# A change to a kernel

A Trainium2 kernel in raw Bass. Each change is traced through the code before it is run; then its result is given, and at the end why.

## The inputs

From the reference program:

~~~python
kernel_name = 'mk_recurrent_d1_jaxref_r8_d03f1b'
_drawn_inputs = setup_inputs
def setup_inputs(seed: int=0):
    np.random.seed(seed)
    _w = jnp.asarray
    def _L0_attn_setup():
        import jax, jax.numpy as jnp
        import numpy as np
        B, SQ, H = (2, 256, 256)
        NH = 16
        HN = H // NH
        key = jax.random.key(seed)
        ks = jax.random.split(key, 6)
        query = jax.random.normal(ks[0], (B, SQ, H), dtype=jnp.float32)
        k_in = jax.random.normal(ks[1], (B, SQ, H), dtype=jnp.float32)
        v_in = jax.random.normal(ks[2], (B, SQ, H), dtype=jnp.float32)
        Wqkv = jax.random.normal(ks[3], (3 * H, H), dtype=jnp.float32) * (1.0 / np.sqrt(H))
        Wproj = jax.random.normal(ks[4], (H, H), dtype=jnp.float32) * (1.0 / np.sqrt(H))
        bproj = jnp.zeros((H,), dtype=jnp.float32)
        return {'query': query, 'key': k_in, 'value': v_in, 'Wqkv': Wqkv, 'Wproj': Wproj, 'bproj': bproj}
    _L0_attn_in = _L0_attn_setup()
    def _L0_ffn_setup():
        import jax, jax.numpy as jnp
        import numpy as np
        L, N, E, H, K = (256, 8, 256, 1024, 8)
        key = jax.random.key(seed)
        ks = jax.random.split(key, 6)
        return {'x': jax.random.normal(ks[0], (L, N, E), dtype=jnp.float32), 'proj1': jax.random.normal(ks[1], (H, E), dtype=jnp.float32) * 0.02, 'proj1_bias': jax.random.normal(ks[2], (H,), dtype=jnp.float32) * 0.02, 'proj2': jax.random.normal(ks[3], (E, H), dtype=jnp.float32) * 0.02, 'proj2_bias': jax.random.normal(ks[4], (E,), dtype=jnp.float32) * 0.02, 'gate_w': jax.random.normal(ks[5], (E, K), dtype=jnp.float32)}
    _L0_ffn_in = _L0_ffn_setup()
    _d = {'L0_attn_query': _L0_attn_in['query'], 'L0_attn_key': _L0_attn_in['key'], 'L0_attn_value': _L0_attn_in['value'], 'L0_attn_Wqkv': _L0_attn_in['Wqkv'], 'L0_attn_Wproj': _L0_attn_in['Wproj'], 'L0_attn_bproj': _L0_attn_in['bproj'], 'L0_ffn_proj1': _L0_ffn_in['proj1'], 'L0_ffn_proj1_bias': _L0_ffn_in['proj1_bias'], 'L0_ffn_proj2': _L0_ffn_in['proj2'], 'L0_ffn_proj2_bias': _L0_ffn_in['proj2_bias'], 'L0_ffn_gate_w': _L0_ffn_in['gate_w']}
    _x0 = _d['L0_attn_query']
    _d['L0_attn_query'] = jax.random.normal(jax.random.fold_in(jax.random.key(seed), 1), (4, 256, 256), dtype=_x0.dtype)
    del _x0
    return _d
def setup_inputs(seed=0):
    import zlib
    import numpy as np
    out = dict(_drawn_inputs(seed))
    spreads = {'L0_attn_bproj': (0.0, 2.0)}
    factors = {'L0_attn_Wqkv': 6.253,
     'L0_attn_Wproj': 6.218,
     'L0_ffn_proj1': 5.661,
     'L0_ffn_proj1_bias': 8.0,
     'L0_ffn_proj2': 4.859,
     'L0_ffn_proj2_bias': 8.0}
    for name, (base, spread) in spreads.items():
        noise = np.random.default_rng([zlib.crc32(name.encode()), seed]).standard_normal(out[name].shape)
        drawn = base * np.exp(spread * noise) if base else spread * noise
        out[name] = jnp.asarray(drawn.astype(out[name].dtype))
    for name, factor in factors.items():
        out[name] = (out[name] * factor).astype(out[name].dtype)
    return out
~~~

## The kernel

This version passes the check below. Parts that the changes do not touch are left out, as marked.

~~~python
import concourse.bass as bass
from concourse import mybir
from contextlib import ExitStack
B, SQ, E = 4, 256, 256
NH, HN = 16, 16
F = 1024
P = 128
TOK = B * SQ
TT = TOK // P
HALF = TOK // 2
KC = E // P
FC = F // P
EPS = 1e-5
SCALE = HN ** -0.5
HP = NH // 2
GROUPS = B * 4
STK = 48
STM = STK + 2
WARM = 5
EARLY = TT // 2
ON_POOL = (2, 3, 4, 5, 6)
BY_ACT = (4, 6)
VW = HN + 1
TOGETHER = [(0, 1, 2), (3, 4, 5), (6, 7, 8), (9,), (10, 11)]
SPOTS = {("F2", 4): (6, 0), ("F2", 5): (7, 0), ("F2", 6): (6, 0), ("F2", 7): (7, 0),
# ... lines 26 to 30 left out
BESIDE = {("PV", 1): ("PV", 0), ("PV", 4): ("PV", 3), ("PV", 7): ("PV", 6), ("PV", 11): ("PV", 10),
          ("PJ", 1): ("PJ", 0), ("PJ", 3): ("PJ", 2)}
LAST = GROUPS - B
CHUNKS = (0, 2, 1, 3)
PAIRS = ([(j, b) for half in range(2) for j in range(2) for b in (2 * half, 2 * half + 1)]
         + [(j, b) for j in range(2, 4) for b in range(B)])
def build_order():
# ... lines 38 to 43 left out
    ffn = [("F2", u, part) for u in range(TT) for part in range(4)]
    filler = [("F1", n) for n in range(FC)] + [("V", 1, p) for p in range(2)]
    filler += ffn[:4 * TT // 2] + [("F1", n) for n in range(FC, 2 * FC)]
    units = [("S", w) for w in range(2 * GROUPS)]
    for ahead in (4, 2, 3, 3, 4, 4, 4, 3, 2, 3, 2):
        order += [filler.pop(0) for _ in range(ahead)] + [units.pop(0) for _ in range(min(3, len(units)))]
    assert not filler and not units
    for j in range(HP // 2):
        order.insert(order.index(("S", 2 * PAIRS.index((j, B - 1)) + 1)) + 1, ("MT", j))
    def st(n):
        return [("ST", w) for w in range(3 * n, min(3 * n + 3, 2 * GROUPS))]
    def f2(u, *parts):
        return [("F2", u, part) for part in parts]
    def pv(*groups):
        return [("PV", g) for g in groups]
    def pj(*tiles):
        return [("PJ", u, kc) for u in tiles for kc in range(KC)]
    def fin(*tiles):
        return [("FIN", u) for u in tiles]
# ... lines 63 to 68 left out
def layer_kernel(nc, x, wqkv, w1, b1, w2, b2, wp, bp, out):
    f32, f32r = mybir.dt.float32, mybir.dt.float32r
    ALU, ACT, AX = mybir.AluOpType, mybir.ActivationFunctionType, mybir.AxisListType
    order = build_order()
    def steps(*kinds):
        return [s for s in order if s[0] in kinds]
    ctx = ExitStack()
    with ctx:
        def sem(name):
            return ctx.enter_context(nc.semaphore(name))
        slab = 53184
        arena = ctx.enter_context(nc.sbuf_tensor("arena", [P, slab], f32))
        base = nc.sbuf_base - slab * 4
        used = [0]
        def at(name, shape, dtype, where=None):
            size = 4
            for n in shape[1:]:
                size *= n
            if where is None:
                where = used[0]
                used[0] += (size + 31) // 32 * 32
                assert used[0] <= slab * 4, (name, used[0])
            return nc.alloc_sbuf_tensor_at(name, shape, dtype, offset=base + where)
        KB = 1024
        hT_at = used[0]
        hTh = at("hTh", [P, FC, HALF], f32r)
        hTl_at = used[0]
        hTl = at("hTl", [P, FC, HALF], f32r)
        hG = at("hG", [P, FC, HALF], f32, hTl_at)
        xs = at("xs", [P, TT, E], f32, hT_at)
        stage_at = used[0]
        stage = at("stage", [P, 2, 4, 2, HALF], f32r)
        PT = at("PT", [P, 4, 2, 2, SQ], f32, stage_at)
        ctxn = at("ctxn", [P, KC, SQ], f32, stage_at + 16 * KB)
# ... lines 103 to 105 left out
        cTh = at("cTh", [P, 2, KC, SQ], f32r, stage_at + 24 * KB)
        cTl = at("cTl", [P, 2, KC, SQ], f32r, stage_at + 28 * KB)
        qs = at("qs", [P, HP, TOK], f32r)
        ks = at("ks", [P, HP, TOK], f32r)
        xTh_at = used[0]
        xTh = at("xTh", [P, KC, TOK], f32r)
        xTl_at = used[0]
        xTl = at("xTl", [P, KC, TOK], f32r)
        xb = at("xb", [P, TT, E], f32, xTh_at)
        fin = at("fin", [P, 4, E], f32, xTl_at)
        bg = at("bg", [P, 2, E], f32, xTl_at + 4 * KB)
        ctxT_last = at("ctxT_last", [P, KC, SQ], f32, xTl_at + 6 * KB)
        w1h_at = used[0]
        w1h = at("w1h", [P, KC, F], f32r)
        PT_more = at("PT_more", [P, 2, 2, 2, SQ], f32, w1h_at)
        w1l_at = used[0]
        w1l = at("w1l", [P, KC, F], f32r)
        w1_raw = at("w1_raw", [P, KC, F], f32, w1l_at)
        PT_last = at("PT_last", [P, 2, 2, 2, SQ], f32, w1l_at)
        w2_at = used[0]
        w2s = at("w2s", [P, FC, 2, E], f32r)
        w2_in_place = at("w2_in_place", [P, FC, 2, E], f32, w2_at)
        wps = at("wps", [P, KC, E], f32)
        wq_at = used[0]
        wqh = at("wqh", [P, 3, KC, E], f32r)
        wql_at = used[0]
        wql = at("wql", [P, 3, KC, E], f32r)
        wqkv_raw = at("wqkv_raw", [P, 3, KC, E], f32, hTl_at)
        gate = at("gate", [P, TT, E], f32, wq_at)
        yh = at("yh", [P, 2, E], f32, wq_at + 8 * KB)
        th = at("th", [P, 2, E], f32, wq_at + 10 * KB)
        VA = at("VA", [P, TT, NH, VW], f32)
        ident = at("ident", [P, P], f32)
        ones = at("ones", [2, SQ], f32)
        warm = at("warm", [P, HALF // 2], f32, stage_at + 28 * KB)
        cd = at("cd", [P, 3, SQ], f32)
        b1s = at("b1s", [P, FC], f32)
        b2s = at("b2s", [P, E], f32)
        bps = at("bps", [P, E], f32)
        stats = at("stats", [P, TT, 6], f32)
        mv = at("mv", [P, TT, 2], f32)
        veps = at("veps", [P, TT], f32)
        mhalf = at("mhalf", [P, TT], f32)
        rstd = at("rstd", [P, TT], f32)
        negm = at("negm", [P, HP // 2, 2, 2, B, 2], f32)
        mt = at("mt", [P, HP // 2, 32], f32)
        mm = at("mm", [P, HP // 2, 2, 32], f32r)
        rc = at("rc", [P, 3, SQ // 32], f32)
        bank = ctx.enter_context(nc.psum_tensor("bank", [P, 8, HALF], f32))
        x_in = [sem(f"x_in{b}") for b in range(B)]
        wqkv_in = [sem(f"wqkv_in{c}") for c in range(3)]
        w1_in, w2_in, wp_in, bias_in = (sem(n) for n in ("w1_in", "w2_in", "wp_in", "bias_in"))
        x_again = sem("x_again")
        stored = [sem(f"stored{u}") for u in range(TT)]
        ident_set, ident_ready, ones_ready, va_ones, mhalf_set = (
            sem(n) for n in ("ident_set", "ident_ready", "ones_ready", "va_ones", "mhalf_set"))
        wqk_hi, wqk_lo, wv_hi, wv_lo, w1_hi, w1_lo, w2_hi, w2_lo = (
            sem(n) for n in ("wqk_hi", "wqk_lo", "wv_hi", "wv_lo", "w1_hi", "w1_lo", "w2_hi", "w2_lo"))
        stats_done, mv_done, veps_done, rstd_done, xn_done = (
            sem(n) for n in ("stats_done", "mv_done", "veps_done", "rstd_done", "xn_done"))
        xt_made, xt_hi, xt_lo = sem("xt_made"), sem("xt_hi"), sem("xt_lo")
        qk_made, qk_hi, qk_lo = sem("qk_made"), sem("qk_hi"), sem("qk_lo")
        v_made, v_out, f1_made, gelu_done = sem("v_made"), sem("v_out"), sem("f1_made"), sem("gelu_done")
        h_hi, h_lo, warm_set = sem("h_hi"), sem("h_lo"), sem("warm_set")
        stacked = [[sem(f"stacked{h}{q}") for q in range(2)] for h in range(2)]
        ones_rows = sem("ones_rows")
        s_made, max_done, st_made, exp_done = sem("s_made"), sem("max_done"), sem("st_made"), sem("exp_done")
        mt_done, m_hi, m_lo = sem("mt_done"), sem("m_hi"), sem("m_lo")
        m_rows = [sem(f"m_rows{j}") for j in range(HP // 2)]
        pv_made, cd_out, rc_done, norm_done, norm_pool = (
            sem(n) for n in ("pv_made", "cd_out", "rc_done", "norm_done", "norm_pool"))
        turned, ct_hi, ct_lo, wp_hi, wp_lo = (sem(n) for n in ("turned", "ct_hi", "ct_lo", "wp_hi", "wp_lo"))
        f2_made, f2_out, b2_half, yh_side, yh_done, yh_part, yh_pool, th_done, gate_done, gate_part, gate_pool, bg_done, xb_done = (
            sem(n) for n in ("f2_made", "f2_out", "b2_half", "yh_side", "yh_done", "yh_part", "yh_pool", "th_done",
                              "gate_done", "gate_part",
                              "gate_pool", "bg_done", "xb_done"))
        pj_made, gated, fin_done, fin_pool = sem("pj_made"), sem("gated"), sem("fin_done"), sem("fin_pool")
        first_f1 = order.index(("F1", 0))
        def banks():
            home, free, taken, turn, count = {}, {}, {}, 0, {}
            for n, s in enumerate(order):
                kind = s[0]
                if kind in ("MT", "GATE", "TURN", "FIN", "KEEP"):
                    continue
                if kind == "QA":
                    home[s] = (4 + s[1],)
                    continue
                if kind == "F2" and s[1] < EARLY and s[2] > 0:
                    continue
                late = s[:2] in SPOTS
                if kind == "XT":
                    home[s] = (2 * (s[1] % 2), 2 * (s[1] % 2) + 1)
                elif kind == "S":
                    home[s] = (2 * (s[1] % 3), 2 * (s[1] % 3) + 1)
                elif kind == "ST":
                    home[s] = (2 * ((s[1] + 2) % 3), 2 * ((s[1] + 2) % 3) + 1)
                elif late:
                    home[s] = (SPOTS[s[:2]][0],)
                else:
                    home[s] = (4 + turn % 4,) if n < first_f1 else (6 + turn % 2,)
                    turn += 1
                beside = BESIDE.get(s[:2])
                free[s] = list(dict.fromkeys(w for k in home[s] for who, w in taken.get(k, ()) if who != beside))
                whole = not late or kind == "PV" or s[2] == (KC - 1 if kind == "PJ" else 3)
                if whole:
                    count[kind] = count.get(kind, 0) + 1
                done = {"XT": xt_lo, "QK": qk_lo, "V": v_out, "F1": gelu_done, "F2": yh_done if late else f2_out,
                        "S": max_done, "ST": exp_done, "PV": cd_out, "PJ": gated}[kind]
                for k in home[s]:
                    taken[k] = [e for e in taken.get(k, ()) if e[0] == beside]
                    if whole:
                        value = count[kind] * (KC if kind == "XT" else 1) - (EARLY if kind == "F2" and late else 0)
                        taken[k].append((s[:2], (done, value)))
            return home, free
        home, free = banks()
        def bank_of(*s):
            return bank[:, home[s][0], :]
        def spot(kind, n):
            k, half = SPOTS[kind, n]
            return bank[:, k, half * E:(half + 1) * E]
        def exp_of(w):
            place = w % 8
            return PT[:, place] if place < 4 else PT_more[:, place - 4] if place < 6 else PT_last[:, place - 6]
        def sums_of(u):
            return gate[:, EARLY + 2 * (u % 2):EARLY + 2 * (u % 2) + 2]
        def scores_of(*s):
            return bank[:, home[s][0]:home[s][0] + 2, :].rearrange("p a (q c) -> p a q c", q=2)
        def ctx_of(j):
            return ctxT_last if j == HP // 2 - 1 else ctxT
        def quarter(w, c, q):
            return w[:, c].rearrange("p k (q g r) -> p k q g r", q=2, r=4)[:, :, q]
        def as_loaded(c, q):
            return wqkv_raw[:, c].rearrange("p k (g q r) -> p k g q r", q=2, r=4)[:, :, :, q]
        out_t = out.rearrange("(b p t) e -> p b t e", p=P, t=2)
        def store(engine, queue, u):
            if u in ON_POOL:
                engine.wait_ge(fin_pool, ON_POOL.index(u) + 1)
            else:
                engine.wait_ge(fin_done, u + 1 - len([n for n in ON_POOL if n < u]))
            queue.dma_start(out_t[:, u // 2, u % 2, :], fin[:, u % 4, :]).then_inc(stored[u], 16)
        def halves_of(g):
            kc, odd = divmod(g % B, 2)
            return ctxn[:, kc, :].rearrange("p (c r) -> p c r", r=32)[:, :, HN * odd:HN * (odd + 1)]
        def by_rows(n):
            return cd[:, n, :].rearrange("p (c r) -> p c r", r=32)
        block = ctx.enter_context(nc.Block())
        @block.sync
        def _(sp):
# ... lines 254 to 270 left out
            for q in range(2):
                for h in range(2):
                    cols = slice(h * HALF, (h + 1) * HALF)
                    for i, stack, parts in ((q, qs, (0, 0, 1)), (2 + q, ks, (0, 1, 0))):
                        sp.wait_ge(qk_hi, 4 * h + CHUNKS.index(i) + 1)
# ... lines 276 to 283 left out
            for par in range(2):
                sp.dma_start(ks[64 * par + STK:64 * par + STM, :, :].bitcast(f32)
                             .rearrange("p h (b t) -> p (h b) t", t=SQ),
                             ones[0:2, None, :].to_broadcast([2, HP * B, SQ])).then_inc(ones_rows, 16)
            for j in range(HP // 2):
                if j == 2:
                    sp.wait_ge(f1_made, 2 * FC)
                    sp.dma_start(xb[:].rearrange("p (b t) e -> p b (t e)", t=2), x_t).then_inc(x_again, 16)
                sp.wait_ge(m_hi, j + 1)
                sp.wait_ge(m_lo, j + 1)
                for m in range(4):
                    for part in range(2):
                        rows = qs[STK + part:P:64, 2 * j:2 * j + 2, :].rearrange("a h (g t) -> a (h g) t", t=P)
                        sp.dma_start(rows[:, :, 32 * m:32 * m + 32].bitcast(f32),
                                     mm[32 * m:32 * m + 32, j, part, :].bitcast(f32)).then_inc(m_rows[j], 16)
            for u in range(TT):
# ... lines 300 to 304 left out
        def _(pool):
# ... lines 306 to 312 left out
            def rsqrt(b):
                pool.wait_ge(veps_done, b + 1)
                nc.gpsimd.tensor_tensor(rstd[:, 2 * b:2 * b + 2], veps[:, 2 * b:2 * b + 2],
                                        mhalf[:, 2 * b:2 * b + 2], ALU.pow).then_inc(rstd_done, 1)
# ... lines 317 to 331 left out
            for kc in range(KC):
                pool.wait_ge(w1_hi, kc + 1)
                nc.gpsimd.tensor_tensor(w1l[:, kc, :], w1_raw[:, kc, :], w1h[:, kc, :].bitcast(f32),
                                        ALU.subtract).then_inc(w1_lo, 1)
            def early_gate(u):
# ... lines 337 to 348 left out
            def split_maxima(j):
                pool.wait_ge(mt_done, j + 1)
                nc.gpsimd.tensor_copy(mm[:, j, 0, :], mt[:, j, :]).then_inc(m_hi, 1)
                pool.wait_ge(m_hi, j + 1)
                nc.gpsimd.tensor_tensor(mm[:, j, 1, :], mt[:, j, :], mm[:, j, 0, :].bitcast(f32),
                                        ALU.subtract).then_inc(m_lo, 1)
            for n in range(2 * FC):
                if n in (3, 4):
                    pool.wait_ge(w2_hi, n - 2)
                    fs = slice(4 * (n - 3), 4 * (n - 3) + 4)
                    nc.gpsimd.tensor_tensor(w2s[:, fs, 1, :], w2_in_place[:, fs, 1, :], w2s[:, fs, 0, :].bitcast(f32),
                                            ALU.subtract).then_inc(w2_lo, 1)
# ... lines 361 to 376 left out
            def add_bias(u):
                if u < EARLY:
                    pool.wait_ge(gate_pool, u + 1)
                else:
                    pool.wait_ge(gate_done, u - EARLY + 1)
                if u >= 2:
                    pool.wait_ge(xb_done, u - 1)
                nc.gpsimd.tensor_tensor(bg[:, u % 2, :], gate[:, u, :], bps[:], ALU.mult).then_inc(bg_done, 1)
                pool.wait_ge(bg_done, u + 1)
                nc.gpsimd.tensor_tensor(xb[:, u, :], xb[:, u, :], bg[:, u % 2, :], ALU.add).then_inc(xb_done, 1)
            n_gate = 0
            for s in order[order.index(("ST", 0)):]:
                if s[0] == "TURN":
# ... lines 390 to 393 left out
                    nc.gpsimd.tensor_copy(cTh[:, j % 2, kc, :], ctxT[:, kc, :]).then_inc(ct_hi, 1)
                if s[0] == "PV" and s[1] >= LAST:
                    n = s[1] - LAST
                    slot = n % 3
                    pool.wait_ge(rc_done, len(TOGETHER) + n + 1)
                    pool.wait_ge(turned, LAST // 2 - KC + n // 2 + 1)
                    nc.gpsimd.tensor_tensor(halves_of(s[1]), by_rows(slot)[:, :, 0:HN],
                                            rc[:, slot, :, None].to_broadcast([P, SQ // 32, HN]),
                                            ALU.mult).then_inc(norm_pool, 1)
                if s[0] == "FIN" and s[1] in ON_POOL:
                    u = s[1]
                    pool.wait_ge(gated, u + 1)
                    pool.wait_ge(xb_done, u + 1)
                    nc.gpsimd.tensor_tensor(fin[:, u % 4, :], fin[:, u % 4, :], xb[:, u, :], ALU.add).then_inc(fin_pool, 1)
                last = 4 if s == ("ST", 0) else s[1] if s[0] == "F2" and s[2] == 3 else TT if s[0] == "GATE" else 0
                while n_gate < last:
                    add_bias(n_gate)
                    n_gate += 1
        @block.scalar
        def _(act):
            act.wait_ge(warm_set, 1)
            nc.scalar.activation(rc[0:1, 0, 0:1], warm[0:1, 0:1], ACT.Gelu)
            def high_wqk(c):
                act.wait_ge(wqkv_in[c], 16)
                for q in range(2):
                    nc.scalar.activation(quarter(wqh, c, q), as_loaded(c, q), ACT.Copy).then_inc(wqk_hi, 1)
            high_wqk(0)
            n_qk = n_v = n_f1 = late = 0
            for s in order:
                if s[0] == "XT":
                    b = s[1]
                    act.wait_ge(xt_made, b + 1)
                    for kc in range(KC):
                        nc.scalar.activation(xTh[:, kc, b * SQ:(b + 1) * SQ], bank[:, home[("XT", b)][kc], 0:SQ],
                                             ACT.Copy).then_inc(xt_hi, 1)
                    if b == 0:
                        high_wqk(1)
                        act.wait_ge(wqkv_in[2], 16)
                        nc.scalar.activation(wqh[:, 2], wqkv_raw[:, 2], ACT.Copy).then_inc(wv_hi, 1)
                elif s[0] == "QK":
                    h, i = s[1:]
                    act.wait_ge(qk_made, n_qk + 1)
                    nc.scalar.activation(stage[:, h, i, 0, :], bank_of(*s), ACT.Copy,
                                         scale=SCALE if i < 2 else 1.0).then_inc(qk_hi, 1)
                    n_qk += 1
                    if n_qk in (2, 4):
                        act.wait_ge(w1_in, 16)
                        kc = n_qk // 2 - 1
                        nc.scalar.activation(w1h[:, kc, :], w1_raw[:, kc, :], ACT.Copy).then_inc(w1_hi, 1)
                elif s[0] == "V":
                    h, p = s[1:]
                    act.wait_ge(v_made, n_v + 1)
                    tt = 4 * h + 2 * p
                    nc.scalar.activation(VA[:, tt:tt + 2, :, 0:HN],
                                         bank_of(*s).rearrange("p (t n d) -> p t n d", t=2, d=HN),
                                         ACT.Copy).then_inc(v_out, 1)
                    n_v += 1
                elif s[0] == "F1":
                    f = s[1] % FC
                    if n_f1 == 0:
                        act.wait_ge(bias_in, 48)
                        act.wait_ge(xt_made, B)
                    if n_f1 in (3, 4):
                        act.wait_ge(w2_in, 16)
                        fs = slice(4 * (n_f1 - 3), 4 * (n_f1 - 3) + 4)
                        nc.scalar.activation(w2s[:, fs, 0, :], w2_in_place[:, fs, 1, :], ACT.Copy).then_inc(w2_hi, 1)
                    if n_f1 == FC:
                        act.wait_ge(f2_made, TT // 2)
                    if n_f1 == FC + 6:
                        act.wait_ge(wp_in, 128)
                        act.wait_ge(stacked[1][0], 192)
                        act.wait_ge(stacked[1][1], 192)
                        nc.scalar.activation(wph[:], wps[:], ACT.Copy).then_inc(wp_hi, 1)
                    act.wait_ge(f1_made, n_f1 + 1)
                    nc.scalar.activation(hG[:, f, :], bank_of(*s), ACT.Gelu,
                                         bias=b1s[:, f:f + 1]).then_inc(gelu_done, 1)
                    n_f1 += 1
                    act.wait_ge(gelu_done, n_f1)
                    nc.scalar.activation(hTh[:, f, :], hG[:, f, :], ACT.Copy).then_inc(h_hi, 1)
                elif s[0] == "ST":
                    w = s[1]
                    act.wait_ge(st_made, w + 1)
                    if w < 4:
                        act.wait_ge(stacked[0][0], 192)
                        act.wait_ge(stacked[0][1], 192)
                    if 4 <= w < 8:
                        act.wait_ge(f1_made, 2 * FC)
                    if w >= 8:
                        act.wait_ge(pv_made, (w - 8) // 2 + 1)
                    nc.scalar.activation(exp_of(w), scores_of(*s), ACT.Exp).then_inc(exp_done, 1)
                    if late and w % 3 == 2:
                        act.wait_ge(yh_done, late - EARLY + 1)
                        if late >= EARLY + 2:
                            act.wait_ge(gate_done, late - EARLY - 1)
                        else:
                            act.wait_ge(gate_pool, late - 1)
                        nc.scalar.activation(th[:, late % 2, :], yh[:, late % 2, :], ACT.Tanh).then_inc(th_done, 1)
                        late = 0
                elif s[0] == "F2" and s[2] == 3 and s[1] < EARLY:
                    u = s[1]
                    if u == 0:
                        act.wait_ge(v_made, 4)
                    act.wait_ge(f2_made, u + 1)
                    if u >= 2:
                        act.wait_ge(gate_pool, u - 1)
                    nc.scalar.activation(sums_of(u).rearrange("p a e -> p (a e)"), bank_of("F2", u, 0), ACT.Copy,
                                         scale=0.5).then_inc(f2_out, 1)
                    act.wait_ge(yh_pool, u + 1)
                    nc.scalar.activation(th[:, u % 2, :], sums_of(u)[:, 0], ACT.Tanh).then_inc(th_done, 1)
                elif s[0] == "F2" and s[2] == 3:
                    late = s[1]
            for u in BY_ACT:
                store(act, act, u)
        @block.vector
        def _(dve):
            def norm_stats(b):
                dve.wait_ge(x_in[b], 16)
                for t in (2 * b, 2 * b + 1):
                    nc.vector.bn_stats(stats[:, t, :], xs[:, t, :]).then_inc(stats_done, 1)
            def norm_eps(b):
                for t in (2 * b, 2 * b + 1):
                    dve.wait_ge(stats_done, t + 1)
                    nc.vector.bn_aggr(mv[:, t, :], stats[:, t, :]).then_inc(mv_done, 1)
                dve.wait_ge(mv_done, 2 * b + 2)
                nc.vector.tensor_scalar_add(veps[:, 2 * b:2 * b + 2], mv[:, 2 * b:2 * b + 2, 1],
                                            EPS).then_inc(veps_done, 1)
            def norm_apply(b):
                dve.wait_ge(rstd_done, b + 1)
                for t in (2 * b, 2 * b + 1):
                    nc.vector.tensor_scalar(xs[:, t, :], xs[:, t, :], mv[:, t, 0:1], rstd[:, t:t + 1],
                                            ALU.subtract, ALU.mult).then_inc(xn_done, 1)
            def turn_back(g):
                j, kc = g // B, g % B // 2
                if g < LAST:
                    dve.wait_ge(norm_done, g + 1)
                else:
                    dve.wait_ge(norm_pool, g - LAST + 1)
                if 1 <= j < HP // 2 - 1:
                    dve.wait_ge(ct_lo, KC * (j - 1) + kc + 1)
                nc.vector.transpose(ctx_of(j)[:, kc, :], ctxn[:, kc, :]).then_inc(turned, 1)
            def finish_gate(u):
                dve.wait_ge(gate_pool, EARLY)
                dve.wait_ge(yh_done, u - EARLY + 1)
                dve.wait_ge(th_done, u + 1)
                nc.vector.scalar_tensor_tensor(gate[:, u, :], th[:, u % 2, :], 1.0, yh[:, u % 2, :],
                                               ALU.add, ALU.mult).then_inc(gate_done, 1)
# ... lines 540 to 550 left out
            for s in order:
                if s[0] == "XT":
                    b = s[1]
                    cols = slice(b * SQ, (b + 1) * SQ)
                    for kc in range(KC):
                        dve.wait_ge(xt_hi, KC * b + kc + 1)
                        nc.vector.tensor_tensor(xTl[:, kc, cols], bank[:, home[("XT", b)][kc], 0:SQ],
                                                xTh[:, kc, cols].bitcast(f32), ALU.subtract).then_inc(xt_lo, 1)
                    if b == 0:
                        norm_apply(1)
# ... lines 561 to 563 left out
                    if b == 1:
                        norm_apply(2)
                        norm_eps(3)
                elif s[0] == "QK":
                    h, i = s[1:]
                    dve.wait_ge(qk_hi, n_qk + 1)
                    nc.vector.scalar_tensor_tensor(stage[:, h, i, 1, :], bank_of(*s),
                                                   SCALE if i < 2 else 1.0, stage[:, h, i, 0, :].bitcast(f32),
                                                   ALU.mult, ALU.subtract).then_inc(qk_lo, 1)
                    n_qk += 1
                    if n_qk == 1:
                        norm_apply(3)
                elif s == ("F1", 4):
                    dve.wait_ge(bias_in, 48)
                    nc.vector.tensor_scalar(b2s[:], b2s[:], 0.5, None, ALU.mult).then_inc(b2_half, 1)
                elif s[0] == "S":
                    j, b = PAIRS[s[1] // 2]
                    dve.wait_ge(s_made, s[1] + 1)
                    nc.vector.tensor_reduce(negm[:, j, :, s[1] % 2, b, :], scores_of(*s),
                                            axis=AX.X, op=ALU.max, negate=True).then_inc(max_done, 1)
                elif s[0] == "MT":
                    j = s[1]
                    dve.wait_ge(max_done, 2 * (PAIRS.index((j, B - 1)) + 1))
                    nc.vector.transpose(mt[:, j, :], negm[:, j].rearrange("p a h b q -> p (a h b q)")).then_inc(mt_done, 1)
                elif s[0] == "PV" and s[1] >= LAST:
                    n = s[1] - LAST
                    slot = n % 3
# ... lines 591 to 597 left out
                    if n == 2:
                        turn_back(s[1] - 1)
                elif s[0] == "PV" and s[1] in (t[-1] for t in TOGETHER):
                    turn, groups = next((n, t) for n, t in enumerate(TOGETHER) if t[-1] == s[1])
                    if groups[0] == 0:
                        dve.wait_ge(stacked[1][0], 192)
                        dve.wait_ge(stacked[1][1], 192)
                    else:
                        dve.wait_ge(norm_done, groups[0])
                    for n, g in enumerate(groups):
                        dve.wait_ge(pv_made, g + 2 if BESIDE.get(("PV", g + 1)) == ("PV", g) else g + 1)
                        nc.vector.transpose(cd[:, n, :], spot("PV", g)).then_inc(cd_out, 1)
                    tv = cd[:].rearrange("p n (c r) -> p n c r", r=32)
                    dve.wait_ge(cd_out, groups[-1] + 1)
                    nc.vector.reciprocal(rc[:, 0:len(groups)], tv[:, 0:len(groups), :, HN]).then_inc(rc_done, 1)
                    dve.wait_ge(rc_done, turn + 1)
                    for n, g in enumerate(groups):
                        j, b = divmod(g, B)
# ... lines 616 to 621 left out
                        if odd:
                            turn_back(g)
                elif s[0] == "F2" and s[2] == 3 and s[1] >= EARLY:
                    u = s[1]
                    if u == EARLY:
                        dve.wait_ge(b2_half, 1)
                    dve.wait_ge(f2_made, u + 1)
                    if u >= EARLY + 2:
                        dve.wait_ge(gate_done, u - EARLY - 1)
                    else:
                        dve.wait_ge(gate_pool, u - 1)
                    nc.vector.scalar_tensor_tensor(yh[:, u % 2, :], bank_of("F2", u, 0)[:, E:2 * E], 0.5, b2s[:],
                                                   ALU.mult, ALU.add).then_inc(yh_side, 1)
                    dve.wait_ge(yh_side, u - EARLY + 1)
                    nc.vector.scalar_tensor_tensor(yh[:, u % 2, :], bank_of("F2", u, 0)[:, 0:E], 0.5, yh[:, u % 2, :],
                                                   ALU.mult, ALU.add).then_inc(yh_done, 1)
                    if u > EARLY:
                        finish_gate(u - 1)
                elif s[0] == "GATE":
                    finish_gate(TT - 1)
                elif s[0] == "TURN":
                    kc, j = s[1:]
                    dve.wait_ge(ct_hi, KC * j + kc + 1)
                    nc.vector.tensor_tensor(cTl[:, j % 2, kc, :], ctxT[:, kc, :],
                                            cTh[:, j % 2, kc, :].bitcast(f32), ALU.subtract).then_inc(ct_lo, 1)
                elif s[0] == "PJ" and s[2] == KC - 1:
                    u = s[1]
                    dve.wait_ge(pj_made, u + 2 if BESIDE.get(("PJ", u + 1)) == ("PJ", u) else u + 1)
                    if u < EARLY:
                        dve.wait_ge(gate_pool, u + 1)
                    else:
                        dve.wait_ge(gate_done, u - EARLY + 1)
                    if 4 <= u < TT - 1:
                        dve.wait_ge(stored[u - 4], 16)
                    nc.vector.tensor_tensor(fin[:, u % 4, :] if u < TT - 1 else spot("PJ", u), spot("PJ", u),
                                            gate[:, u, :], ALU.mult).then_inc(gated, 1)
                    if u == 4:
                        turn_back(GROUPS - 1)
                elif s[0] == "FIN" and s[1] not in ON_POOL:
                    u = s[1]
                    dve.wait_ge(gated, u + 1)
                    dve.wait_ge(xb_done, u + 1)
                    if u == TT - 1:
                        dve.wait_ge(stored[u - 4], 16)
                    nc.vector.tensor_tensor(fin[:, u % 4, :], fin[:, u % 4, :] if u < TT - 1 else spot("PJ", u),
                                            xb[:, u, :], ALU.add).then_inc(fin_done, 1)
        @block.tensor
        def _(pe):
            def product(dst, lhs, rhs, chunks, first=True, last=True, rhs_hi=None, lhs_lo=None, rhs_lo=None,
                        passes=((0, 0), (1, 0), (0, 1))):
                todo = [(kc, a, b) for a, b in passes for kc in chunks]
                for n, (kc, a, b) in enumerate(todo):
                    if rhs_hi and (a, b) == (0, 0):
                        pe.wait_ge(rhs_hi[0], rhs_hi[1] + kc + 1)
                    if rhs_lo and (a, b) == (0, 1):
                        pe.wait_ge(rhs_lo[0], rhs_lo[1] + kc + 1)
                    if lhs_lo and (a, b, kc) == (1, 0, chunks[0]):
                        pe.wait_ge(*lhs_lo)
                    m = nc.tensor.matmul(dst, lhs(kc, a), rhs(kc, b), start=first and n == 0,
                                         stop=last and n == len(todo) - 1)
                return m
            def wait_free(s):
                for done, value in free[s]:
                    pe.wait_ge(done, value)
            def warm_up():
                for _ in range(WARM):
                    nc.tensor.matmul(bank[:, 7, 0:HALF // 2], warm[:, 0:P], warm[:], start=True, stop=True)
            def project(s, at, width, **passes):
                i = s[2]
                cols = slice(at, at + width)
                seen = KC * (cols.stop // SQ - 1)
                return product(bank_of(*s)[:, at % HALF:at % HALF + width],
                               lambda kc, a: (wqh, wql)[a][:, i // 2, kc, (i % 2) * P:(i % 2 + 1) * P],
                               lambda kc, a: (xTh, xTl)[a][:, kc, cols], range(KC),
                               rhs_hi=(xt_hi, seen), lhs_lo=(wqk_lo, i + 1), rhs_lo=(xt_lo, seen), **passes)
            pe.wait_ge(warm_set, 1)
            warm_up()
            pe.wait_ge(ident_ready, 1)
            for s in order:
                if s[0] == "XT":
                    b = s[1]
                    wait_free(s)
                    for t in range(2):
                        pe.wait_ge(xn_done, 2 * b + t + 1)
                        for kc in range(KC):
                            last = nc.tensor.transpose(bank[:, home[("XT", b)][kc], 0:SQ][:, t * P:(t + 1) * P],
                                                       xs[:, 2 * b + t, kc * P:(kc + 1) * P], ident[:])
                    last.then_inc(xt_made, 1)
                elif s[0] == "KEEP":
                    nc.tensor.matmul(bank[:, s[1], 0:P], warm[:, 0:P], warm[:, 0:P], start=True, stop=True)
                elif s[0] == "QA":
                    pe.wait_ge(wqk_hi, s[1] + 1)
                    end = (1, 0) if s[1] >= 2 else (0, 1)
                    project(("QK", 0, s[1]), 0, SQ, passes=(s[2:],), first=s[2:] == (0, 0), last=s[2:] == end)
                elif s[0] == "QK":
                    h, i = s[1:]
                    pe.wait_ge(wqk_hi, i + 1)
                    wait_free(s)
                    last = project(s, h * HALF + (SQ if h == 0 else 0), SQ if h == 0 else HALF)
                    last.then_inc(qk_made, 1)
                elif s[0] == "V":
                    h, p = s[1:]
                    pe.wait_ge(wv_lo, 1)
                    wait_free(s)
                    for t in range(2):
                        c = (4 * h + 2 * p + t) * P
                        last = product(bank_of(*s)[:, t * E:(t + 1) * E],
                                       lambda kc, a: (xTh, xTl)[a][:, kc, c:c + P],
                                       lambda kc, a: (wqh, wql)[a][:, 2, kc, :], range(KC))
                    last.then_inc(v_made, 1)
                elif s[0] == "F1":
                    h, f = divmod(s[1], FC)
                    pe.wait_ge(w1_hi, 2)
                    wait_free(s)
                    product(bank_of(*s),
                            lambda kc, a: (w1h, w1l)[a][:, kc, f * P:(f + 1) * P],
                            lambda kc, a: (xTh, xTl)[a][:, kc, h * HALF:(h + 1) * HALF], range(KC),
                            lhs_lo=(w1_lo, 2)).then_inc(f1_made, 1)
                elif s[0] == "S":
                    j, b = PAIRS[s[1] // 2]
                    hp = 2 * j + s[1] % 2
                    if s[1] % 2 == 0 and (j, b) in ((0, 0), (0, 2), (2, 0), (2, 2)):
                        pe.wait_ge(stacked[b // 2][j // 2], 192)
                    wait_free(s)
                    for qt in range(2):
                        for par in range(2):
                            rows = slice(64 * par, 64 * par + STK)
                            c = b * SQ + qt * P
                            last = nc.tensor.matmul(scores_of(*s)[:, par, qt, :], qs[rows, hp, c:c + P],
                                                    ks[rows, hp, b * SQ:(b + 1) * SQ], start=True, stop=True)
                    last.then_inc(s_made, 1)
                elif s[0] == "ST":
                    j, b = divmod(s[1] // 2, B)
                    hp = 2 * j + s[1] % 2
                    if b == 0 and s[1] % 2 == 0:
                        pe.wait_ge(m_rows[j], 128)
                        pe.wait_ge(ones_rows, 32)
                    wait_free(s)
                    for kt in range(2):
                        for par in range(2):
                            rows = slice(64 * par, 64 * par + STM)
                            c = b * SQ + kt * P
                            last = nc.tensor.matmul(scores_of(*s)[:, par, kt, :], ks[rows, hp, c:c + P],
                                                    qs[rows, hp, b * SQ:(b + 1) * SQ], start=True, stop=True)
                    last.then_inc(st_made, 1)
                elif s[0] == "F2":
                    u, part = s[1:]
                    fs = range(2 * part, 2 * part + 2)
                    c = (u % 4) * P
                    pe.wait_ge(h_lo, FC * (u // 4) + fs[-1] + 1)
                    if part == 0:
                        pe.wait_ge(w2_lo, 2)
                    if part == 0 or u >= EARLY:
                        wait_free(s)
                    for fc in fs:
                        for low in ((False, True) if fc < FC - 1 else (True, False)):
                            if low:
                                m = nc.tensor.matmul(bank_of("F2", u, 0)[:, 0:E], hTl[:, fc, c:c + P], w2s[:, fc, 0, :],
                                                     start=False, stop=False)
                            else:
                                m = nc.tensor.matmul(bank_of("F2", u, 0), hTh[:, fc, c:c + P],
                                                     w2s[:, fc].rearrange("p a e -> p (a e)"),
                                                     start=fc == 0, stop=fc == FC - 1)
                    if part == 3:
                        m.then_inc(f2_made, 1)
                elif s[0] == "PV":
                    g = s[1]
                    j, b = divmod(g, B)
                    pe.wait_ge(exp_done, 2 * g + 2)
                    if g == 0:
                        pe.wait_ge(v_out, 4)
                        pe.wait_ge(va_ones, 1)
                        pe.wait_ge(gelu_done, 2 * FC)
                    wait_free(s)
                    for kt in range(2):
                        for m in range(4):
                            w = 2 * g + m // 2
                            last = nc.tensor.matmul(spot("PV", g)[32 * m:32 * m + VW, :], VA[:, 2 * b + kt, 4 * j + m, :],
                                                    exp_of(w)[:, m % 2, kt, :], start=(kt == 0), stop=(kt == 1))
                    last.then_inc(pv_made, 1)
                elif s[0] == "PJ":
                    u, kc = s[1:]
                    j, qt = divmod(u, 2)
                    if u == 0:
                        pe.wait_ge(wp_lo, 1)
                    wait_free(s)
                    if j == HP // 2 - 1:
                        pe.wait_ge(turned, KC * j + kc + 1)
                        last = nc.tensor.matmul(spot("PJ", u), ctx_of(j)[:, kc, qt * P:(qt + 1) * P],
                                                wps[:, kc, :], start=kc == 0, stop=kc == KC - 1)
                    else:
                        pe.wait_ge(ct_hi, KC * j + kc + 1)
                        last = product(spot("PJ", u),
                                       lambda k, a: (cTh, cTl)[a][:, j % 2, k, qt * P:(qt + 1) * P],
# ... lines 816 to 820 left out
def kernel(**inputs):
# ... lines 822 to 829 left out
    def chunks(wt):
        return np.ascontiguousarray(wt.reshape(-1, P, wt.shape[1]).transpose(1, 0, 2))
# ... lines 832 to 843 left out
    args = [nc.dram_tensor(n, v.shape, f32, kind="ExternalInput").ap() for n, v in arrays.items()]
    out = nc.dram_tensor("out", (TOK, E), f32, kind="ExternalOutput").ap()
# ... lines 846 to 849 left out
~~~

## The check

Each version is built for the chip and then run in the instruction-level simulator with its race detector on. The run must end, and the outputs must be finite and agree with the reference within bounds. A version can fail by a data race, a semaphore race, a deadlock, NaN or inf, wrong values, a read of memory that it has not written, or a refusal by the build. The simulator fills memory that was never written with NaN and refuses most reads of bytes that still belong to an earlier tile.

## Change 1, to the kernel above

~~~diff
--- before.py
+++ after.py
@@ -168,7 +168,7 @@
         v_made, v_out, f1_made, gelu_done = sem("v_made"), sem("v_out"), sem("f1_made"), sem("gelu_done")
         h_hi, h_lo, warm_set = sem("h_hi"), sem("h_lo"), sem("warm_set")
         stacked = [[sem(f"stacked{h}{q}") for q in range(2)] for h in range(2)]
-        ones_rows = sem("ones_rows")
+        ones_rows, f1_half = sem("ones_rows"), sem("f1_half")
         s_made, max_done, st_made, exp_done = sem("s_made"), sem("max_done"), sem("st_made"), sem("exp_done")
         mt_done, m_hi, m_lo = sem("mt_done"), sem("m_hi"), sem("m_lo")
         m_rows = [sem(f"m_rows{j}") for j in range(HP // 2)]
@@ -464,7 +464,7 @@
                         act.wait_ge(stacked[1][0], 192)
                         act.wait_ge(stacked[1][1], 192)
                         nc.scalar.activation(wph[:], wps[:], ACT.Copy).then_inc(wp_hi, 1)
-                    act.wait_ge(f1_made, n_f1 + 1)
+                    act.wait_ge(f1_made, 4 if n_f1 == 2 else n_f1 + 1)
                     nc.scalar.activation(hG[:, f, :], bank_of(*s), ACT.Gelu,
                                          bias=b1s[:, f:f + 1]).then_inc(gelu_done, 1)
                     n_f1 += 1
@@ -729,6 +729,28 @@
                                        lambda kc, a: (xTh, xTl)[a][:, kc, c:c + P],
                                        lambda kc, a: (wqh, wql)[a][:, 2, kc, :], range(KC))
                     last.then_inc(v_made, 1)
+                elif s in (("F1", 2), ("F1", 3)):
+                    if s[1] == 3:
+                        continue
+                    both = (s, ("F1", 3))
+                    for one in both:
+                        wait_free(one)
+                    for turn in range(2):
+                        if turn == 1:
+                            pe.wait_ge(f1_half, 2)
+                        for a, b in ((0, 0), (1, 0), (0, 1)):
+                            for kc in range(KC):
+                                for half in range(2):
+                                    one = both[turn ^ half]
+                                    rows = slice(64 * half, 64 * half + 64)
+                                    n = (a, b, kc)
+                                    m = nc.tensor.matmul(bank_of(*one),
+                                                         (w1h, w1l)[a][rows, kc, one[1] * P:(one[1] + 1) * P],
+                                                         (xTh, xTl)[b][rows, kc, 0:HALF],
+                                                         start=turn == 0 and n == (0, 0, 0),
+                                                         stop=turn == 1 and n == (0, 1, KC - 1))
+                                    if n == (0, 1, KC - 1):
+                                        m.then_inc(f1_made if turn == 1 else f1_half, 1)
                 elif s[0] == "F1":
                     h, f = divmod(s[1], FC)
                     pe.wait_ge(w1_hi, 2)
~~~

### Trace

1. The hunks in order.
 - Hunk 1 adds one semaphore, `f1_half`, beside `ones_rows`.
 - Hunk 2 changes the ScalarE wait before the Gelu of unit `n_f1`: for `n_f1 == 2` the value of `f1_made` becomes 4, otherwise it stays `n_f1 + 1`.
 - Hunk 3 adds a TensorE branch for `("F1", 2)` and `("F1", 3)`, placed before the general F1 branch. It touches the banks of these two units, `w1h`, `w1l`, `xTh` and `xTl` at partitions 0-63 and 64-127, and the semaphores `f1_half` and `f1_made`.

2. Hunk 1, the semaphore supply. The printed declarations come to about a hundred names, and the Trainium skill's overview gives 256 semaphores per NeuronCore, of which some are reserved. One more fits. `f1_half` is incremented and waited on only in the new branch.

3. Hunk 3, place in the order. `build_order` is partly left out, but the printed lines give `filler` as F1 0 to 7 first, and the first batch pops `ahead = 4` of them. So F1 0, 1, 2, 3 are appended together and followed by S 0, 1, 2. The MT insertions come after S units. On the printed lines nothing stands between F1 2 and F1 3, so handling both at F1 2 and executing `continue` at F1 3 moves F1 3 past no other unit. The branch order catches both tuples before `elif s[0] == "F1"`.

4. Banks. From `first_f1` on, `home[s] = (6 + turn % 2,)` and `turn` rises by one per unit. Four consecutive units alternate, so F1 0 and F1 2 share one bank, call it X, and F1 1 and F1 3 share the other, Y. F1 2 and F1 3 are therefore in different banks.

5. Freeing and deadlock. Can `wait_free(("F1", 3))`, issued before any matmul of F1 2, wait on something that needs F1 2? For X, `free` holds `(gelu_done, 1)`, from F1 0. For Y it holds `(gelu_done, 2)`, from F1 1. ScalarE reaches those Gelus after `f1_made` 1 and 2, both raised by earlier matmuls, and nothing there needs unit 2. The special waits of ScalarE on `w2_in` come at `n_f1` 3 and 4, after both. No cycle closes here.

6. The loops by hand. Turn 0, first trip: a=0, b=0, kc=0, half=0 gives `both[0]`, F1 2 in X, rows 0-63, `start=True`. Half=1 gives `both[1]`, F1 3 in Y, rows 64-127, `start=True`. A middle trip of turn 0, a=1, b=0, kc=1: `w1l` rows times `xTh` rows, the same two banks, no start.
 The last trip, (0, 1, 1): half 0 increments `f1_half` to 1, half 1 to 2.
 Turn 1 swaps: half=0 gives `both[1]`, F1 3 in Y with rows 0-63. Half=1 gives `both[0]`, F1 2 in X with rows 64-127. No start is set; `stop` is set on (0, 1, 1), and each of the two last matmuls increments `f1_made`, to 3 and 4.

7. Does every product appear once? For X: rows 0-63 in turn 0 and rows 64-127 in turn 1, each with 3 passes by 2 chunks, 12 matmuls. Together the row halves make the full 128-row contraction. The passes (hi,hi), (lo,hi), (hi,lo) equal the default `passes` of `product`, with `a` on the weights and `b` on x. The same holds for Y. The column slice `one[1] * P` is 256:384 for unit 2 and 384:512 for unit 3, and `0:HALF` is right because both units are below `FC`. Only the summation order differs.

8. Written bits. The start matmul writes 128 partitions by 512 columns, so its zero region is the whole bank in all four quadrants, and every element is then marked written. The other 11 matmuls add. The two starts are in different banks, so neither clears the other's bits, and turn 1 adds onto the partial sums because it has no start.

9. Suspicion: do two row tiles meet in one bank? The Trainium skill's PSUM page states that TensorE writes from different row tiles into one bank at once collide, and queue order alone does not prevent it. Within turn 0, row tile 0 goes only to X and row tile 64 only to Y. Turn 1 exchanges them, and `pe.wait_ge(f1_half, 2)` stands before its first matmul. The increments sit on the last matmul of each half, and the TensorE page states that matmuls start and complete in program order, so value 2 means that all 12 of turn 0 are finished. The exchange is ordered by a real completion signal.

10. Neighbours on TensorE. Before: F1 0 and F1 1, full-height writes to X and Y, whose Gelus have completed under `gelu_done` 1 and 2. After: S 0 uses banks 0 and 1. F1 4, in X or Y, passes `wait_free` first, with `gelu_done` at 3 or 4, which follows `f1_made` 4. The full-height matmul cannot reach those banks while a half-height one is in flight.

11. Hunk 2, the reader. Half 0 of turn 1 finishes Y first, so `f1_made` 3 would mean that F1 3, not F1 2, is done. At `n_f1 == 2` ScalarE waits for 4, which is both. At `n_f1 == 3` it waits for `n_f1 + 1 = 4`, already met. F1 4 raises it to 5, and the usual counting resumes; the total remains `2 * FC` = 16, which later waits use. All increments come from one engine in order, so each waited value has a single meaning. The two Gelus read X and Y only after the last write of each.

12. Waits dropped: the general branch had `pe.wait_ge(w1_hi, 2)` and `lhs_lo=(w1_lo, 2)`. F1 0 executed both on the same engine earlier, and these counters are not lowered in the printed code. The general F1 branch passes no `rhs_hi` or `rhs_lo`; the QK units with h=0 already waited on `xt_hi` and `xt_lo` for columns up to 512. `w1l` and `xTl` are therefore written before their first read here.

13. Operand legality. Stationary is 64 rows by 128 columns, moving 64 by 512, output one bank of 512 fp32. Start partitions are 0 and 64 on both operands, as the tile position needs. The S units use f32r operands starting at 0 and 64 too, with 48 rows, into separate banks. Names `one`, `both`, `half`, `rows`, `turn` and `m` are local to the block, and no later branch reads them stale.

14. Weighing. No certain or possible fault was found. The riskiest access is the first turn-1 write into Y by row tile 0, where row tile 64 wrote before; `pe.wait_ge(f1_half, 2)` closes it. The early completion of F1 3 is covered by `4 if n_f1 == 2`. What remains is the unprinted part of `build_order`, which could separate units 2 and 3, though the printed lines keep them adjacent. The forecast is that the version passes.

Verdict before the run: it passes the check (chance of passing: 90 in 100).

### Result

The version passed the check. It also gave the right result on a Trainium2 chip.

## Why change 1 passed

A near version failed with a data race:

~~~text
PsumBankConflict: PSUM bank conflict (core 0): Activation READ(bank) and the earlier PE WRITE(bank) both use PSUM bank 6, partitions 0-31, and nothing orders them: the earlier instruction is PE instruction #155 and engine Activation is only synchronized with PE instructions through #154.
Prior Instruction I-1337 :  PE Matmult out=[dt.float32@bank_set+3072:[[4096, 128], [1, 512]]] in=[dt.float32r@xTl_64_set+132096:[[2048, 64], [1, 512]], dt.float32r@w1h_69_set+132352:[[2048, 64], [1, 128]]] start_tensor_calc=False stop_tensor_calc=True tile_size=(64, 128) tile_position=(64, 0)  update:S[f1_made]++1
[cut]
~~~

From that version to this one:

~~~diff
--- before.py
+++ after.py
@@ -465,5 +465,5 @@
                         act.wait_ge(stacked[1][1], 192)
                         nc.scalar.activation(wph[:], wps[:], ACT.Copy).then_inc(wp_hi, 1)
-                    act.wait_ge(f1_made, n_f1 + 1)
+                    act.wait_ge(f1_made, 4 if n_f1 == 2 else n_f1 + 1)
                     nc.scalar.activation(hG[:, f, :], bank_of(*s), ACT.Gelu,
                                          bias=b1s[:, f:f + 1]).then_inc(gelu_done, 1)
~~~

The two units share one branch and finish out of order. In turn 1, `one = both[turn ^ half]` gives half 0 to F1 3 and half 1 to F1 2, so F1 3's last matmul raises `f1_made` to 3 and F1 2's raises it to 4. ScalarE still takes F1 2 first. The line that holds is `act.wait_ge(f1_made, 4 if n_f1 == 2 else n_f1 + 1)`.

The near version had `n_f1 + 1`, which is 3 there. Its message fits: the prior write is a matmul with `tile_position=(64, 0)`, inputs `w1h` and `xTl`, `stop_tensor_calc=True` and `update:S[f1_made]++1`, which is F1 2's closing matmul, #155. Activation was synchronized only through #154, by the code's issue order F1 3's closing matmul. The Gelu could thus read bank 6 while the last product was being added. The rule, from the code, is that a count names the n-th increment, not unit n.

The other delicate place is the exchange of row tiles between banks. `pe.wait_ge(f1_half, 2)` orders it, and the PSUM skill page says different row tiles must not meet in one bank. Removing that wait was not run.

The trace in hindsight. The forecast was right. Step 11 decided it: F1 3 finishes first, and the wait for 4 covers both units. The near version's message confirms exactly that hazard. Recounted: 12 matmuls per bank, 12 per turn, `f1_half` reaching 2, `f1_made` 3 then 4, total 16; X is bank 6. Steps 3 and 12 rested partly on left-out lines of `build_order`: step 3 for F1 2 and F1 3 staying adjacent, step 12 for QK preceding F1. The pass, with the right result on the chip, shows that neither point left a fault in this order; it does not show the left-out lines themselves.

To carry over. When two work units are interleaved so that they finish in another order than their consumer takes them, recount which increment of a shared semaphore each unit makes and check every consumer's wait value. When half-height matmuls swap row tiles between PSUM banks, check that a completion wait separates the two turns.
